# A change to a kernel

A Trainium2 kernel in raw Bass. Each change is traced through the code before it is run; then its result is given, and at the end why.

## The inputs

From the reference program:

~~~python
kernel_name = 'mk_conv_attn_hybrid_d2_conv_nchw128_c48a10'
~~~

The reference program's inputs, by name, type and shape:

~~~text
x: float32 [4, 128, 64, 64]
L0_conv_norm_w: float32 [128]
L0_conv_norm_b: float32 [128]
L0_conv_Wq: float32 [128, 128]
L0_conv_bq: float32 [128]
L0_conv_Wk: float32 [128, 128]
L0_conv_bk: float32 [128]
L0_conv_Wv: float32 [128, 128]
L0_conv_bv: float32 [128]
L0_conv_Wo: float32 [128, 128]
L0_conv_bo: float32 [128]
L1_attn_W_kv: float32 [2048, 128]
L1_attn_q_proj: float32 [8, 128]
L1_ffn_router_w: float32 [128, 8]
L1_ffn_router_b: float32 [8]
L1_ffn_expert_w: float32 [8, 128, 128]
L1_ffn_expert_b: float32 [8, 128]
~~~

## The kernel

This version passes the check below. Parts that the changes do not touch are left out, as marked.

~~~python
# ... lines 1 to 3 stand in the diff
F32 = mybir.dt.float32
F32R = mybir.dt.float32r
ALU = mybir.AluOpType
ACT = mybir.ActivationFunctionType
AX = mybir.AxisListType
ds = bass.ds
C = 128
# ... lines 11 to 17 stand in the diff
    QT = QB // C
    NB = N // QB
    KT = N // C
    CK = N // BANK
    GT = BANK // C
# ... lines 23 to 28 stand in the diff
    LEAD = KT + 4
    QRING = 3
    x_v = x.rearrange("b c h w -> b c (h w)")
    with ExitStack() as ctx:
        def sb(name, shape, dt=F32):
            return ctx.enter_context(nc.sbuf_tensor(name, shape, dt))
# ... lines 35 to 45 stand in the diff
        p_hi, p_lo = sb("p_hi", [C, RING, QB], F32R), sb("p_lo", [C, RING, QB], F32R)
# ... lines 47 to 53 stand in the diff
        bvo = sb("bvo", [C, 1])
        bn = sb("bn", [C, CK, 6])
# ... lines 56 to 59 left out
        epsc = sb("epsc", [C, 1])
# ... lines 61 to 64 left out
        rb_sb = sb("rb_sb", [C, 2, QB])
        inv_d = nc.dram_tensor("inverse_rows", (BLOCKS, C * QT), F32, kind="Internal").ap()
        def psum(name, shape):
# ... lines 68 to 74 stand in the diff
        gn_pe, gn_ln, gn_rs, h_done = sem("gn_pe"), sem("gn_ln"), sem("gn_rs"), sem("h_done")
        kp_pe, k_cp, k_cp32, k_diff, k_h, k_l = (sem(n) for n in ("kp_pe", "k_cp", "k_cp32", "k_diff", "k_h", "k_l"))
        vp_pe, v_h, v_l = sem("vp_pe"), sem("v_h"), sem("v_l")
        q_pe, q_h, q_l = sem("q_pe"), sem("q_h"), sem("q_l")
        m_pe, m_max, nm_done, sh_done = sem("m_pe"), sem("m_max"), sem("nm_done"), sem("sh_done")
        s_pe, exp_done, hi_done, lo_done, sum_done, pv_pe = (
            sem(n) for n in ("s_pe", "exp_done", "hi_done", "lo_done", "sum_done", "pv_pe"))
        den_pe, inv_done, inv_out, on_done, t_done = (
            sem(n) for n in ("den_pe", "inv_done", "inv_out", "on_done", "t_done"))
        rb_in = [sem(f"rb_in{i}") for i in range(2)]
        BN = CK + 3
        block = ctx.enter_context(nc.Block())
        def after(eng, s, count):
            if count > 0:
                eng.wait_ge(s, count)
# ... lines 90 to 108 left out
        def _(sp):
# ... lines 110 to 115 left out
            for b in range(B):
                if b + 1 < B:
                    sp.wait_ge(x_in, 32 * (b + 1))
                    after(sp, t_out, 16 * b * NB)
                    for c in range(2):
                        sp.dma_start(xb[:, (b + 1) % 2, c * N // 2:(c + 1) * N // 2],
# ... lines 122 to 127 stand in the diff
                    after(sp, on_done, n - 1)
# ... lines 129 to 135 stand in the diff
            nc.gpsimd.memset(gavg[:], float(GROUPS) / C).then_inc(const_a, 1)
            nc.gpsimd.memset(epsc[:], EPS).then_inc(const_b, 1)
            nc.gpsimd.memset(ones[:], 1.0).then_inc(const_b, 1)
# ... lines 139 to 158 left out
            def difference(c):
# ... lines 160 to 165 left out
                nc.gpsimd.tensor_tensor(kd[:, second], k32[:, c % 2, HALF:BANK], k32[:, c % 2, 0:HALF],
                                        ALU.subtract).then_inc(k_diff, 1)
            for c in range(CK):
                difference(c)
# ... lines 170 to 175 stand in the diff
                if g < TILES and wrapped(g, GT + 2) is not None:
                    key_low(*wrapped(g, GT + 2))
        @block.tensor
        def _(pe):
# ... lines 180 to 185 left out
            def project_q(n):
# ... lines 187 to 193 left out
                if n >= 2 and n % NB == 0:
                    pe.wait_ge(k_diff, (n // NB) * CK + 5)
                if n % NB == NB - 1:
                    after(pe, gn_step, (n // NB + 1) * 4 + 2 if n // NB + 1 < B else 0)
                if n >= 2 and n % NB == 1:
# ... lines 199 to 204 stand in the diff
                pe.wait_ge(h_done, b * CK + c + 1)
                if b == 0:
                    after(pe, k_cp32, c - 1)
                    dst = om_ps[:, c % 2, :]
# ... lines 209 to 218 left out
            def project_v(b, c):
# ... lines 220 to 223 left out
                else:
# ... lines 225 to 229 left out
                    if c >= 7:
                        pe.wait_ge(inv_done, n + 1)
                for i in range(GT):
# ... lines 233 to 238 stand in the diff
                if c == 0:
                    pe.wait_ge(q_h, n + 1)
                if i == 0 and sub == 0:
                    pe.wait_ge(k_cp, b * CK + chunk + 1)
# ... lines 243 to 273 left out
            def denominators(n):
                pe.wait_ge(sum_done, (n + 1) * KT)
                pe.wait_ge(q_l, min(n + 3, BLOCKS))
                if n % NB == NB - 1 and n + 1 < BLOCKS:
                    pe.wait_ge(v_l, (n // NB + 1) * CK + 7)
# ... lines 279 to 284 stand in the diff
            pe.wait_ge(w_in, 160)
            pe.wait_ge(const_b, 5)
            pe.transpose(om_ps[:, 0, 0:C], wv[:], ident[:]).then_inc(wt_pe, 1)
# ... lines 288 to 300 left out
            for g in range(TILES + LAG):
# ... lines 302 to 308 left out
                if g < TILES:
# ... lines 310 to 313 left out
                    if wrapped(g, 2 * GT) is not None:
                        project_v(*wrapped(g, 2 * GT))
                    if n and t == den_slot(i):
# ... lines 317 to 322 stand in the diff
        @block.scalar
        def _(act):
# ... lines 325 to 358 left out
            def high(g):
                act.wait_ge(exp_done, g + 1)
                after(act, pv_pe, g - RING + 1)
                nc.scalar.copy(p_hi[:, g % RING, :], pf[:, g % RING, :]).then_inc(hi_done, 1)
# ... lines 363 to 367 left out
            def normalise(b, c):
                act.wait_ge(gn_step, b * 4 + 4)
                if b:
# ... lines 371 to 376 stand in the diff
            act.wait_ge(wp_pe, 1)
            nc.scalar.copy(wvo[:], om_ps[:, 0, 0:C]).then_inc(wp_cp, 1)
# ... lines 379 to 389 left out
            for g in range(TILES + 1):
# ... lines 391 to 395 left out
                if g < TILES:
# ... lines 397 to 402 left out
                    if g and wrapped(g - 1, 2 * GT) is not None:
                        high_v(*wrapped(g - 1, 2 * GT))
                    if t == q_slot(i) + 1 and n + 2 < BLOCKS:
# ... lines 406 to 411 stand in the diff
                        if t >= KT - CK:
                            normalise(b + 1, t - (KT - CK))
        @block.vector
        def _(dve):
# ... lines 416 to 498 left out
            def scale_shift(b):
                dve.wait_ge(gn_rs, b + 1)
                nc.vector.tensor_tensor(ga[:], gst[:, 5:6], gnw, ALU.mult).then_inc(gn_tmp, 1)
                dve.wait_ge(gn_tmp, b * 2 + 2)
# ... lines 503 to 508 stand in the diff
            channel_moments(0)
# ... lines 510 to 521 left out
            for g in range(TILES + 1):
# ... lines 523 to 527 left out
                if g < TILES:
# ... lines 529 to 532 left out
                    if g and wrapped(g - 1, 2 * GT) is not None:
                        low_v(*wrapped(g - 1, 2 * GT))
                    if n and t == den_slot(i) + 1:
# ... lines 536 to 541 stand in the diff
                        moments(b + 1, 2 * (i - 1) + t // 20)
                    if i == NB - 3 and b + 1 < B:
# ... lines 544 to 547 left out
                        if t == 15:
# ... lines 549 to 555 stand in the diff
    E = router_w.shape[1]
    TOK = BANK
    SUPERS = N // TOK
    NBLK = B * SUPERS
    TT = TOK // C
    QUAD = 32
# ... lines 562 to 564 left out
    NP, NV, NX = 8, 9, 7
    HALF = HEADS // 2
    YP = HEADS + 1
    GATE = 22
    FAR = 1.0e30
# ... lines 570 to 576 stand in the diff
        def psum(name, shape):
# ... lines 578 to 601 stand in the diff
        sk = sb("sk", [C, HEADS, TOK])
        bq = sb("bq", [C, 3, HALF, TOK])
# ... lines 604 to 608 left out
        v_r, rs_r = sb("v_r", [C, TOK]), sb("rs_r", [C, TOK])
# ... lines 610 to 612 left out
        top1, top2, place1, place2, share, gap = (sb(n, [C, GRP]) for n in ("top1", "top2", "place1", "place2", "share", "gap"))
# ... lines 614 to 621 stand in the diff
        g_ps = psum("g_ps", [C, 2, BANK])
        mo_ps = psum("mo_ps", [C, BANK])
        st_ps = psum("st_ps", [C, BANK])
        tp_in = [sem(f"tp_in{i}") for i in range(NP)]
        tv_in = [sem(f"tv_in{i}") for i in range(NV)]
# ... lines 627 to 636 stand in the diff
        k_pe, k_act, s_pe = sem("k_pe"), sem("k_act"), sem("s_pe")
        m_dve, d_dve, e_act, u_dve, ri_dve, b_dve = (
            sem(n) for n in ("m_dve", "d_dve", "e_act", "u_dve", "ri_dve", "b_dve"))
# ... lines 640 to 647 left out
        def after(eng, s, count):
            if count > 0:
                eng.wait_ge(s, count)
# ... lines 651 to 669 left out
        def _(sp):
# ... lines 671 to 676 stand in the diff
                if i >= NV:
                    sp.wait_ge(t_out[i % NV], 16 * (i // NV))
                sp.dma_start(tv[:, i % NV, :], t_dram[:, b * N + s * TOK:b * N + (s + 1) * TOK]).then_inc(tv_in[i % NV], 16)
            def store(i):
                s, b, cols = place(i)
# ... lines 682 to 693 stand in the diff
                sp.wait_ge(b_dve, s + 1)
                for g in range(4):
                    sp.dma_start(rows_d[s, :, g, :], b_r[QUAD * g:QUAD * g + 2 * B, :]).then_inc(rows_out, 16)
            def weight_spread(i, j):
# ... lines 698 to 727 stand in the diff
                    store(f - 1)
# ... lines 729 to 744 left out
            for r in range(NV):
# ... lines 746 to 771 stand in the diff
            def low(i):
# ... lines 773 to 775 left out
            def add_head(v, h):
# ... lines 777 to 785 left out
                if h == HALF - 1 or h == HEADS - 1:
                    s, b, cols = place(v)
                    lo = h - (HALF - 1)
# ... lines 789 to 795 stand in the diff
                    if stage(k + 1) and h == 1:
# ... lines 797 to 802 left out
        def _(pe):
# ... lines 804 to 822 stand in the diff
                    mm = pe.matmul(st_ps[QUAD * b:QUAD * (b + 1), :], ez[:], sq[:, b, :], start=False, stop=True)
                mm.then_inc(lg_pe, 1)
            def turn_logits(s):
                pe.wait_ge(lg_act, s + 1)
                for c in range(TT):
                    mm = pe.transpose(st_ps[:, c * C:(c + 1) * C], l_sb[:, c * C:(c + 1) * C], ident[:])
# ... lines 829 to 844 left out
            def value(v, h):
# ... lines 846 to 848 left out
                project(v_ps[:, h % 2, :], h, 1, v).then_inc(v_pe, 1)
            def row_sums(k, half):
                s, b, cols = place(k)
# ... lines 852 to 857 stand in the diff
                    mm = pe.matmul(row_ps[QUAD * g:QUAD * (g + 1), :], qz[:, h, 7 - r:7 - r + QUAD], sk[:, h, :],
                                   start=(b == 0 and half == 0), stop=(b == B - 1 and half == 1))
# ... lines 860 to 868 left out
            def expert_bias(f):
                s, b, cols = place(f)
                after(pe, out_dve, f)
                pe.matmul(mo_ps[:], eb_hi[:, b, :], gt[:, s % 2, :], start=True, stop=False)
                pe.matmul(mo_ps[:], eb_lo[:, b, :], gt[:, s % 2, :], start=False, stop=False)
# ... lines 874 to 899 stand in the diff
                    if stage(f) and h == 0:
# ... lines 901 to 925 left out
        @block.scalar
# ... lines 927 to 944 stand in the diff
                after(act, v_pe, (i - NX + 1) * HEADS)
                nc.scalar.copy(xh[:, i % NX, :], xf[:]).then_inc(xh_act, 1)
# ... lines 947 to 952 left out
            def old_weight(v, h):
                q = 2 * v + h // HALF
                act.wait_ge(b_in[q % 3], 16 * (q // 3 + 1))
                after(act, y_pool, (v - 1) * YP + (HALF if h < HALF else YP))
                nc.scalar.activation(ay[:, h, :], bq[:, q % 3, h % HALF, :], ACT.Identity, bias=ones[:],
# ... lines 958 to 964 stand in the diff
                nc.scalar.copy(l_sb[:], st_ps[:]).then_inc(lg_act, 1)
# ... lines 966 to 968 left out
            def gate_scale(s):
                act.wait_ge(var2_dve, s + 1)
                after(act, gate, GATE * s)
                nc.scalar.activation(rst2[:], var2[:], ACT.Ln, bias=epsc[:]).then_inc(ln2_act, 1)
                act.wait_ge(ln2_act, s + 1)
                nc.scalar.activation(rst2[:], rst2[:], ACT.Exp, scale=-0.5).then_inc(rst2_act, 1)
# ... lines 975 to 1002 stand in the diff
                    if stage(v):
# ... lines 1004 to 1034 left out
                    if norm2_at(j, 2) is not None and h == 4:
                        s = norm2_at(j, 2)
                        act.wait_ge(gate, GATE * s + 15)
                        nc.scalar.activation(share[:], gap[:], ACT.Tanh, scale=0.5).then_inc(th_act, 1)
                    if norm2_at(j, 2) is not None and h == 7:
                        hold_gates(norm2_at(j, 2))
# ... lines 1041 to 1050 stand in the diff
                after(dve, d_dve, s)
                nc.vector.tensor_tensor_scan(m_r[:], row_ps[:], zeros[:], LOWEST if s == 0 else m_r[:, TOK - 1:TOK],
                                             ALU.max, ALU.add).then_inc(m_dve, 1)
# ... lines 1054 to 1097 left out
            def token_variance(s):
                x = turned()
                dve.wait_ge(msq2_act, s + 1)
                nc.vector.tensor_tensor(var2[:].unsqueeze(2), x[:, :, E + 1:E + 2], msq2[:].unsqueeze(2),
                                        ALU.subtract).then_inc(gate, 1)
                dve.wait_ge(gate, GATE * s + 1)
                nc.vector.tensor_scalar(var2[:], var2[:], 0.0, None, ALU.max).then_inc(var2_dve, 1)
            def gates(s, slot):
# ... lines 1106 to 1150 left out
                if slot == 6:
                    ready(20)
                    hi, lo = g32[:, :, 0:16], g32[:, :, 16:32]
# ... lines 1154 to 1177 stand in the diff
            for b in range(B):
                rows = slice(QUAD * b, QUAD * (b + 1))
                nc.vector.tensor_copy(eb_hi[rows, b, :], ebf[rows, :]).then_inc(cst0, 1)
            dve.wait_ge(cst0, 1 + B)
            for b in range(B):
# ... lines 1183 to 1189 stand in the diff
                v, f = j - V_LAG, j - F_LAG
# ... lines 1191 to 1222 left out
def hybrid_layers(nc, x, norm_w, norm_b, Wq, bq, Wk, bk, Wv, bv, Wo, bo, W_kv, q_proj, router_w, router_b,
# ... lines 1224 to 1231 stand in the diff
_OUTS = [((4, 128, 64, 64), 'float32')]
# ... lines 1233 to 1243 left out
    for i, (shape, dtype) in enumerate(_OUTS):
# ... lines 1245 to 1250 left out
~~~

## The check

Each version is built for the chip and then run in the instruction-level simulator with its race detector on. The run must end, and the outputs must be finite and agree with the reference within bounds. A version can fail by a data race, a semaphore race, a deadlock, NaN or inf, wrong values, a read of memory that it has not written, or a refusal by the build. The simulator fills memory that was never written with NaN and refuses most reads of bytes that still belong to an earlier tile.

## Change 1, to the kernel above

~~~diff
--- before.py
+++ after.py
@@ -1,3 +1,4 @@
+from collections import namedtuple
 from contextlib import ExitStack
 import concourse.bass as bass
 from concourse import mybir
@@ -11,7 +12,9 @@
 BANK = 512
 GROUPS = 32
 EPS = 1e-5
-def softmax_attention(nc, x, norm_w, norm_b, Wq, bq, Wk, bk, Wv, bv, Wo, bo, t_dram):
+Both = namedtuple("Both", "tp rb ident w ew rwz mc")
+def softmax_attention(nc, x, norm_w, norm_b, Wq, bq, Wk, bk, Wv, bv, Wo, bo, W_kv, router_w, expert_w, t_dram, rs_d,
+                      both, tok_out):
     B, _, H, W = x.shape
     N = H * W
     QB = BANK
@@ -23,6 +26,11 @@
     BLOCKS = B * NB
     TILES = BLOCKS * KT
     HALF = 2 * C
+    QUAD = 32
+    E = router_w.shape[1]
+    HEADS = W_kv.shape[0] // (2 * C)
+    W_AT, E_AT, L_AT = BLOCKS - 6, BLOCKS - 5, BLOCKS - 2
+    W_SLOTS = (5, 10, 15, 20)
     SCALE = float(C) ** -0.5
     LAG = 3
     RING = 4
@@ -35,11 +43,9 @@
         def sem(name):
             return ctx.enter_context(nc.semaphore(name))
         xb = sb("xb", [C, 2, N])
-        hn = sb("hn", [C, N])
-        kp = sb("kp", [C, N], F32R)
+        hn, k32 = both.tp[:].rearrange("p a n -> p (a n)"), both.rb
         kd = sb("kd", [C, N])
         kd_hi, kd_lo = sb("kd_hi", [C, N], F32R), sb("kd_lo", [C, N], F32R)
-        k32 = sb("k32", [C, 2, BANK])
         v_hi, v_lo = sb("v_hi", [C, KT, C], F32R), sb("v_lo", [C, KT, C], F32R)
         q_hi, q_lo = sb("q_hi", [C, QRING, QB], F32R), sb("q_lo", [C, QRING, QB], F32R)
         pf = sb("pf", [C, RING, QB])
@@ -47,7 +53,13 @@
         shift = sb("shift", [C, 2, QB], F32R)
         wq, wk, wv, wo = (sb(n, [C, C]) for n in ("wq", "wk", "wv", "wo"))
         wvo, wvT = sb("wvo", [C, C]), sb("wvT", [C, C])
-        ident, gavg = sb("ident", [C, C]), sb("gavg", [C, C])
+        ident, gavg, center = both.ident, sb("gavg", [C, C]), sb("center", [C, C])
+        kp, w_hi, w_lo = both.w, both.w[:, 0:4 * BANK], both.w[:, 4 * BANK:8 * BANK]
+        ew, rwz, mc = both.ew[:].rearrange("p e c -> p (e c)"), both.rwz, both.mc
+        rw, wsum = sb("rw", [C, router_w.shape[1]]), sb("wsum", [C, 2 * HEADS])
+        wkv = kd[:, 0:4 * BANK].rearrange("p (x c) -> p x c", c=C)
+        ewf, lsq = kd[:, 4 * BANK:6 * BANK], xb[:, 0, 0:4 * BANK].rearrange("p (b n) -> p b n", n=BANK)
+        v_r, rs_r = kd[:, 6 * BANK:7 * BANK], kd[:, 7 * BANK:8 * BANK]
         ones, ones_r = sb("ones0", [C, C]), sb("ones_r", [C, C], F32R)
         cols = sb("cols", [C, 6])
         gnw, gnb, bqc, bkc, bvc, boc = (cols[:, i:i + 1] for i in range(6))
@@ -68,7 +80,13 @@
             return ctx.enter_context(nc.psum_tensor(name, shape, F32))
         s_ps, m_ps, om_ps = psum("s_ps", [C, 2, BANK]), psum("m_ps", [C, 2, BANK]), psum("om_ps", [C, 2, BANK])
         sum_ps, pj_ps = psum("sum_ps", [C, BANK]), psum("pj_ps", [C, BANK])
-        w_in, x_in, t_out = sem("w_in"), sem("x_in"), sem("t_out")
+        w_in, x_in, t_out = sem("w_in"), sem("x_in"), tok_out
+        wkv_in, tp_in, rs_out, rb2_in = sem("wkv_in0"), sem("tp_in_first"), sem("rs_out0"), sem("rb_in_first")
+        cst, ctr, wsum_done, wc_done, wt_pe2, wt_hi, wt_lo = (
+            sem(n) for n in ("cst", "ctr", "wsum_done", "wc_done", "wt_pe2", "wt_hi0", "wt_lo0"))
+        ec_pe, ec_act, sqa_act, mean_pe, m2_act, sqmean_pe, diff_dve, var_dve, ln_act, rs_act = (
+            sem(n + "_0") for n in ("ec_pe", "ec_act", "sqa_act", "mean_pe", "m2_act", "sqmean_pe", "diff_dve", "var_dve",
+                                    "ln_act", "rs_act"))
         const_a, const_b = sem("const_a"), sem("const_b")
         wt_pe, wt_cp, wp_pe, wp_cp = sem("wt_pe"), sem("wt_cp"), sem("wp_pe"), sem("wp_cp")
         bn_done, gn_step, gn_tmp = sem("bn_done"), sem("gn_step"), sem("gn_tmp")
@@ -122,6 +140,24 @@
                                      x_v[b + 1, :, c * N // 2:(c + 1) * N // 2]).then_inc(x_in, 16)
                 for i in range(NB):
                     n = b * NB + i
+                    if n == W_AT - 1:
+                        sp.wait_ge(k_l, B * CK)
+                        sp.dma_start(wkv, W_kv.rearrange("(h d two) c -> d h two c", h=HEADS, two=2)).then_inc(wkv_in, 16)
+                        sp.dma_start(ewf.rearrange("p (e c) -> p e c", c=C), expert_w.rearrange("e c d -> c e d")).then_inc(wkv_in, 16)
+                        sp.dma_start(rw[:], router_w).then_inc(wkv_in, 16)
+                    if n == L_AT - 1:
+                        sp.wait_ge(q_pe, BLOCKS)
+                        sp.wait_ge(t_out, 16 * n)
+                        for m in range(2 * B):
+                            u, a = divmod(m, B)
+                            sp.dma_start(both.tp[:, m, :], t_dram[:, a * N + u * QB:a * N + (u + 1) * QB]).then_inc(tp_in, 16)
+                    if n == L_AT:
+                        sp.wait_ge(rs_act, 1)
+                        for a in range(B):
+                            sp.dma_start(rs_d[0, a:a + 1, :], rs_r[QUAD * a:QUAD * a + 1, :]).then_inc(rs_out, 16)
+                        sp.wait_ge(rs_out, 16 * B)
+                        for a in range(2):
+                            sp.dma_start(both.rb[:, a, :], rs_d[0, a:a + 1, :].to_broadcast([C, QB])).then_inc(rb2_in, 16)
                     sp.wait_ge(inv_done, n + 1)
                     sp.dma_start(inv_d[n].rearrange("(p i) -> p i", i=QT), rinv[:, n % 2, :]).then_inc(inv_out, 16)
                     sp.wait_ge(inv_out, 16 * (n + 1))
@@ -129,7 +165,8 @@
                     sp.dma_start(rb_sb[:, n % 2, :], inv_d[n:n + 1, :].to_broadcast([C, QB])).then_inc(rb_in[n % 2], 16)
                     sp.wait_ge(t_done, n + 1)
                     sp.dma_start(t_dram[:, n * QB:(n + 1) * QB], xb[:, b % 2, i * QB:(i + 1) * QB]).then_inc(t_out, 16)
-            sp.wait_ge(t_out, 16 * BLOCKS)
+            sp.wait_ge(tp_in, 16 * 2 * B)
+            sp.wait_ge(rb2_in, 32)
         @block.gpsimd
         def _(pool):
             nc.gpsimd.memset(ident[:], 0.0).then_inc(const_a, 1)
@@ -170,6 +207,8 @@
                 if c:
                     key_low(0, c - 1)
             key_low(0, CK - 1)
+            nc.gpsimd.memset(mc[:], 1.0 / C).then_inc(cst, 1)
+            nc.gpsimd.memset(rwz[:], 0.0).then_inc(cst, 1)
             for g in range(TILES + 1):
                 if g >= 1:
                     low(g - 1)
@@ -199,6 +238,8 @@
                     pe.wait_ge(v_l, (n // NB) * CK + 4)
                 if n >= 2 and n % NB == 2:
                     pe.wait_ge(v_l, (n // NB) * CK + (CK if n > NB else 6))
+                if n == E_AT + 2:
+                    pe.wait_ge(ec_act, 3)
                 s = n % NB
                 pe.matmul(pj_ps[:], wq[:], hn[:, s * QB:(s + 1) * QB], start=True, stop=True).then_inc(q_pe, 1)
             def project_k(b, c):
@@ -233,6 +274,39 @@
                     kt = c * GT + i
                     mm = pe.matmul(pj_ps[:, i * C:(i + 1) * C], hn[:, kt * C:(kt + 1) * C], wvo[:], start=True, stop=True)
                 mm.then_inc(vp_pe, 1)
+            def turn_weights(g):
+                pe.wait_ge(wc_done, g + 1)
+                if g == 0:
+                    pe.wait_ge(inv_done, BLOCKS - 1)
+                else:
+                    pe.wait_ge(wt_lo, g)
+                for i in range(GT):
+                    mm = pe.transpose(pj_ps[:, i * C:(i + 1) * C], wkv[:, g * GT + i, :], ident[:])
+                mm.then_inc(wt_pe2, 1)
+            def center_experts(g):
+                pe.wait_ge(ctr, 1)
+                pe.wait_ge(wkv_in, 48)
+                if g == 0:
+                    pe.wait_ge(inv_done, E_AT)
+                else:
+                    pe.wait_ge(ec_act, g)
+                if g < 2:
+                    pe.matmul(pj_ps[:], center[:], ewf[:, g * BANK:(g + 1) * BANK], start=True, stop=True).then_inc(ec_pe, 1)
+                else:
+                    pe.matmul(pj_ps[:, 0:E], center[:], rw[:], start=True, stop=True).then_inc(ec_pe, 1)
+            def token_means():
+                pe.wait_ge(tp_in, 16 * 2 * B)
+                pe.wait_ge(cst, 2)
+                pe.wait_ge(inv_done, L_AT)
+                for a in range(B):
+                    mm = pe.matmul(pj_ps[QUAD * a:QUAD * (a + 1), :], mc[:], both.tp[:, a, :], start=True, stop=True)
+                mm.then_inc(mean_pe, 1)
+            def token_square_means():
+                pe.wait_ge(m2_act, 1)
+                pe.wait_ge(sqa_act, B)
+                for a in range(B):
+                    mm = pe.matmul(pj_ps[QUAD * a:QUAD * (a + 1), :], mc[:], lsq[:, a, :], start=True, stop=True)
+                mm.then_inc(sqmean_pe, 1)
             def row_scores(j):
                 n, c, b, i = at(j)
                 chunk, sub = divmod(c, QT)
@@ -279,6 +353,10 @@
                 elif n % NB == NB - 2 and n // NB + 1 < B:
                     pe.wait_ge(k_diff, (n // NB + 2) * CK)
                 after(pe, inv_done, n)
+                if n == BLOCKS - 1:
+                    pe.wait_ge(wt_lo, 4)
+                if n == L_AT:
+                    pe.wait_ge(diff_dve, 1)
                 for i in range(QT):
                     mm = pe.matmul(pj_ps[:, i:i + 1], den[:, i * C:(i + 1) * C], ones[:, 0:1], start=True, stop=True)
                 mm.then_inc(den_pe, 1)
@@ -317,6 +395,14 @@
                         denominators(n - 1)
                     if t == q_slot(i) and n + 2 < BLOCKS:
                         project_q(n + 2)
+                    if n == BLOCKS - 1 and t - 2 in W_SLOTS:
+                        turn_weights(W_SLOTS.index(t - 2))
+                    if n == E_AT and t in (6, 9, 12):
+                        center_experts(t // 3 - 2)
+                    if n == L_AT and t == 5:
+                        token_means()
+                    if n == L_AT and t == 9:
+                        token_square_means()
                     if i == NB - 3 and t == 12 and b + 1 < B:
                         group_means(b + 1)
             denominators(BLOCKS - 1)
@@ -371,6 +457,31 @@
                     act.wait_ge(q_pe, b * NB)
                 nc.scalar.activation(hn[:, c * BANK:(c + 1) * BANK], xb[:, b % 2, c * BANK:(c + 1) * BANK], ACT.Identity,
                                      bias=gb[:], scale=ga[:]).then_inc(h_done, 1)
+            def high_weights(g):
+                act.wait_ge(wt_pe2, g + 1)
+                act.wait_ge(m_pe, TILES)
+                nc.scalar.copy(w_hi[:, g * BANK:(g + 1) * BANK], pj_ps[:]).then_inc(wt_hi, 1)
+            def hold_experts(g):
+                act.wait_ge(ec_pe, g + 1)
+                if g < 2:
+                    nc.scalar.copy(ew[:, g * BANK:(g + 1) * BANK], pj_ps[:]).then_inc(ec_act, 1)
+                else:
+                    act.wait_ge(cst, 2)
+                    nc.scalar.copy(rwz[:, 0:E], pj_ps[:, 0:E]).then_inc(ec_act, 1)
+            def square_tokens(a):
+                act.wait_ge(tp_in, 16 * 2 * B)
+                act.wait_ge(t_out, 16 * (B - 1) * NB)
+                nc.scalar.activation(lsq[:, a, :], both.tp[:, a, :], ACT.Square).then_inc(sqa_act, 1)
+            def square_of_means():
+                act.wait_ge(mean_pe, 1)
+                nc.scalar.activation(v_r, pj_ps[:], ACT.Square).then_inc(m2_act, 1)
+            def token_scale(part):
+                if part == 0:
+                    act.wait_ge(var_dve, 1)
+                    nc.scalar.activation(rs_r, v_r, ACT.Ln, bias=epsc[:]).then_inc(ln_act, 1)
+                else:
+                    act.wait_ge(ln_act, 1)
+                    nc.scalar.activation(rs_r, rs_r, ACT.Exp, scale=-0.5).then_inc(rs_act, 1)
             nc.scalar.preload_act_table_set("natural_log_exp_and_others")
             act.wait_ge(wt_pe, 1)
             nc.scalar.copy(wvT[:], om_ps[:, 0, 0:C]).then_inc(wt_cp, 1)
@@ -406,6 +517,16 @@
                         high_q(n + 2)
                     if t == 29 and n + 1 < BLOCKS:
                         shifts(n + 1)
+                    if n == BLOCKS - 1 and t - 3 in W_SLOTS:
+                        high_weights(W_SLOTS.index(t - 3))
+                    if n == E_AT and t in (7, 10, 13):
+                        hold_experts(t // 3 - 2)
+                    if n == L_AT and 4 <= t < 4 + B:
+                        square_tokens(t - 4)
+                    if n == L_AT and t == 8:
+                        square_of_means()
+                    if n == L_AT and t in (13, 15):
+                        token_scale(t // 15)
                     if i == NB - 3 and b + 1 < B:
                         if t == 14:
                             group_scale(b + 1)
@@ -503,6 +624,25 @@
                 nc.vector.tensor_tensor(gtmp[:], gst[:, 0:1], ga[:], ALU.mult).then_inc(bn_done, 1)
                 dve.wait_ge(bn_done, b * BN + BN)
                 nc.vector.tensor_tensor(gb[:], gnb, gtmp[:], ALU.subtract).then_inc(gn_step, 1)
+            def weight_sums(g):
+                dve.wait_ge(wkv_in, 48)
+                nc.vector.tensor_reduce(wsum[:, g * GT:(g + 1) * GT], wkv[:, g * GT:(g + 1) * GT, :], AX.X,
+                                        ALU.add).then_inc(wsum_done, 1)
+            def center_weights(g):
+                dve.wait_ge(wsum_done, g + 1)
+                part = wkv[:, g * GT:(g + 1) * GT, :]
+                nc.vector.scalar_tensor_tensor(out=part, in0=wsum[:, g * GT:(g + 1) * GT].unsqueeze(2).to_broadcast([C, GT, C]),
+                                               scalar=-1.0 / C, in1=part, op0=ALU.mult, op1=ALU.add).then_inc(wc_done, 1)
+            def low_weights(g):
+                dve.wait_ge(wt_hi, g + 1)
+                cols = slice(g * BANK, (g + 1) * BANK)
+                nc.vector.tensor_tensor(w_lo[:, cols], pj_ps[:], w_hi[:, cols].bitcast(F32), ALU.subtract).then_inc(wt_lo, 1)
+            def token_variance():
+                dve.wait_ge(sqmean_pe, 1)
+                dve.wait_ge(m2_act, 1)
+                nc.vector.tensor_tensor(v_r, pj_ps[:], v_r, ALU.subtract).then_inc(diff_dve, 1)
+                dve.wait_ge(diff_dve, 1)
+                nc.vector.tensor_scalar(v_r, v_r, 0.0, None, ALU.max).then_inc(var_dve, 1)
             dve.wait_ge(x_in, 32)
             for c in range(CK):
                 moments(0, c)
@@ -536,6 +676,16 @@
                         inverse(n - 1)
                     if n and t == 10:
                         finish(n - 1)
+                    if n == W_AT and t in W_SLOTS:
+                        weight_sums(W_SLOTS.index(t))
+                    if n == W_AT and t - 1 in W_SLOTS:
+                        center_weights(W_SLOTS.index(t - 1))
+                    if n == BLOCKS - 1 and t - 4 in W_SLOTS:
+                        low_weights(W_SLOTS.index(t - 4))
+                    if n == E_AT and t == 4:
+                        nc.vector.tensor_scalar(center[:], ident[:], -1.0 / C, None, ALU.add).then_inc(ctr, 1)
+                    if n == L_AT and t == 11:
+                        token_variance()
                     if t == q_slot(i) + 2 and n + 2 < BLOCKS:
                         low_q(n + 2)
                     if 1 <= i <= 4 and b + 1 < B and t in (12, 20):
@@ -549,7 +699,7 @@
                             scale_shift(b + 1)
             inverse(BLOCKS - 1)
             finish(BLOCKS - 1)
-def scan_attention_and_experts(nc, t_dram, W_kv, q_proj, router_w, router_b, expert_w, expert_b, out):
+def scan_attention_and_experts(nc, t_dram, rs_d, both, tok_out, q_proj, router_w, router_b, expert_b, out):
     B, _, H, W = out.shape
     N = H * W
     HEADS = q_proj.shape[0]
@@ -570,7 +720,6 @@
     LOWEST = -3.0e38
     out_v = out.rearrange("b c h w -> b c (h w)")
     rows_d = nc.dram_tensor("weight_rows", (SUPERS, B * 2, HALF, TOK), F32, kind="Internal").ap()
-    rs_d = nc.dram_tensor("norm_rows", (SUPERS, B, TOK), F32, kind="Internal").ap()
     with ExitStack() as ctx:
         def sb(name, shape, dt=F32):
             return ctx.enter_context(nc.sbuf_tensor(name, shape, dt))
@@ -578,24 +727,20 @@
             return ctx.enter_context(nc.psum_tensor(name, shape, F32))
         def sem(name):
             return ctx.enter_context(nc.semaphore(name))
-        w_hi, w_lo = sb("w_hi", [C, HEADS, 2, C], F32R), sb("w_lo", [C, HEADS, 2, C], F32R)
-        ew = sb("ew", [C, E, C])
+        w_hi, w_lo = (both.w[:, 4 * BANK * k:4 * BANK * (k + 1)].rearrange("p (h w c) -> p h w c", h=HEADS, w=2) for k in range(2))
+        ew, tp, rb = both.ew, both.tp, both.rb
+        rwz, mc, ident = both.rwz, both.mc, both.ident
         ebf = sb("ebf", [C, C])
         eb_hi, eb_lo = sb("eb_hi", [C, B, C], F32R), sb("eb_lo", [C, B, C], F32R)
         qcol = sb("qcol", [C, HEADS])
         qz = sb("qz", [C, HEADS, QUAD + 7])
-        rw = sb("rw", [C, E])
-        rwz, ez, mc = sb("rwz", [C, QUAD]), sb("ez", [C, QUAD]), sb("mc", [C, QUAD])
+        ez = sb("ez", [C, QUAD])
         rbias = sb("rbias", [C, E])
-        ident, center = sb("ident1", [C, C]), sb("center", [C, C])
         sel = sb("sel", [C, B, E], F32R)
         late = sb("late", [C, E])
         zeros = sb("zeros", [C, TOK])
         epsc, ones = sb("epsc1", [C, 1]), sb("ones", [C, 1])
-        wsum = sb("wsum", [C, 2 * HEADS])
-        tp = sb("tp", [C, NP, TOK])
         tv = sb("tv", [C, NV, TOK])
-        rb = sb("rb", [C, 2, TOK])
         xf = sb("xf", [C, TOK])
         xh, xl = sb("xh", [C, NX, TOK], F32R), sb("xl", [C, NX, TOK], F32R)
         sq = sb("sq", [C, B, TOK])
@@ -614,8 +759,6 @@
         pick1, pick2 = sb("pick1", [C, GRP, E]), sb("pick2", [C, GRP, E])
         g32 = sb("g32", [C, GRP, QUAD])
         gt = sb("gt", [C, 2, TOK], F32R)
-        wkv = bq[:, 0, :, :].rearrange("p h n -> p (h n)").rearrange("p (x c) -> p x c", c=C)
-        ewf = bq[:, 1, 0:2, :].rearrange("p h n -> p (h n)")
         v_ps = psum("v_ps", [C, 2, BANK])
         k_ps = psum("k_ps", [C, BANK])
         row_ps = psum("row_ps", [C, BANK])
@@ -627,10 +770,8 @@
         t_out = [sem(f"t_out{i}") for i in range(NV)]
         b_in = [sem(f"b_in{i}") for i in range(3)]
         rb_in = [sem(f"rb_in{i}") for i in range(2)]
-        wkv_in, ew_in, w_in, rows_out, rs_out = (sem(n) for n in ("wkv_in", "ew_in", "w_in", "rows_out", "rs_out"))
+        w_in, rows_out, rs_out = (sem(n) for n in ("w_in", "rows_out", "rs_out"))
         cst0, cst1, cst2, cst3 = (sem(n) for n in ("cst0", "cst1", "cst2", "cst3"))
-        wc_dve, wt_pe, wt_hi, wt_lo = (sem(n) for n in ("wc_dve", "wt_pe", "wt_hi", "wt_lo"))
-        ec_pe, ec_act = sem("ec_pe"), sem("ec_act")
         sqa_act, mean_pe, m2_act, sqmean_pe, diff_dve, var_dve, ln_act, rs_act = (
             sem(n) for n in ("sqa_act", "mean_pe", "m2_act", "sqmean_pe", "diff_dve", "var_dve", "ln_act", "rs_act"))
         xf_pool, xh_act, xl_pool = sem("xf_pool"), sem("xh_act"), sem("xl_pool")
@@ -671,6 +812,8 @@
             def load_p(i):
                 s, b, cols = place(i)
                 after(sp, xf_pool, i - NP + 1)
+                if i == NBLK - 1:
+                    sp.wait_ge(tok_out, 16 * NBLK)
                 sp.dma_start(tp[:, i % NP, :], t_dram[:, b * N + s * TOK:b * N + (s + 1) * TOK]).then_inc(tp_in[i % NP], 16)
             def load_v(i):
                 s, b, cols = place(i)
@@ -682,12 +825,12 @@
                 sp.wait_ge(out_dve, i + 1)
                 sp.dma_start(out_v[b, :, cols], tv[:, i % NV, :]).then_inc(t_out[i % NV], 16)
             def norm_rows(s):
-                sp.wait_ge(rs_act, s + 1)
+                sp.wait_ge(rs_act, s)
                 for b in range(B):
                     sp.dma_start(rs_d[s, b:b + 1, :], rs_r[QUAD * b:QUAD * b + 1, :]).then_inc(rs_out, 16)
             def norm_spread(i):
                 s, b, cols = place(i)
-                sp.wait_ge(rs_out, 16 * B * (s + 1))
+                after(sp, rs_out, 16 * B * s)
                 after(sp, xf_pool, i - 1)
                 sp.dma_start(rb[:, i % 2, :], rs_d[s, b:b + 1, :].to_broadcast([C, TOK])).then_inc(rb_in[i % 2], 16)
             def weight_rows(s):
@@ -698,30 +841,17 @@
                 s, b, cols = place(i)
                 q = 2 * i + j
                 sp.wait_ge(rows_out, 64 * (s + 1))
-                if q < 3:
-                    sp.wait_ge(wt_pe, HALF)
-                    sp.wait_ge(ec_pe, 2)
-                else:
+                if q >= 3:
                     sp.wait_ge(z_dve, HALF * (q - 2))
                     sp.wait_ge(a_act, HALF * (q - 2))
                 src = rows_d[s, 2 * b + j:2 * b + j + 1, :, :].rearrange("o g n -> o (g n)")
                 sp.dma_start(bq[:, q % 3, :, :].rearrange("p g n -> p (g n)"),
                              src.to_broadcast([C, HALF * TOK])).then_inc(b_in[q % 3], 16)
-            for i in range(B):
-                load_p(i)
-            sp.dma_start(wkv, W_kv.rearrange("(h d two) c -> d h two c", h=HEADS, two=2)).then_inc(wkv_in, 16)
-            sp.dma_start(ewf.rearrange("p (e c) -> p e c", c=C), expert_w.rearrange("e c d -> c e d")).then_inc(ew_in, 16)
             sp.dma_start(qcol[:], q_proj.rearrange("h d -> d h"), allow_slow_non_contiguous=True).then_inc(w_in, 16)
-            sp.dma_start(rw[:], router_w).then_inc(w_in, 16)
             sp.dma_start(rbias[:], router_b.rearrange("(o e) -> o e", o=1).to_broadcast([C, E])).then_inc(w_in, 16)
             sp.wait_ge(cst0, 1)
             for r in range(8):
                 sp.dma_start(ebf[16 * r + E:16 * r + 2 * E, :], expert_b).then_inc(w_in, 16)
-            for i in range(B, NP):
-                load_p(i)
-            norm_rows(0)
-            norm_spread(0)
-            norm_spread(1)
             for j in range(STEPS + 1):
                 k, v, f = j, j - V_LAG, j - F_LAG
                 if stage(f - 1):
@@ -746,26 +876,9 @@
                 sp.wait_ge(t_out[r], 16 * len(range(r, NBLK, NV)))
         @block.gpsimd
         def _(pool):
-            nc.gpsimd.memset(ebf[:], 0.0).then_inc(cst0, 1)
-            nc.gpsimd.memset(mc[:], 1.0 / C).then_inc(cst1, 1)
-            nc.gpsimd.memset(epsc[:], EPS).then_inc(cst1, 1)
-            nc.gpsimd.memset(ident[:], 0.0).then_inc(cst1, 1)
-            nc.gpsimd.memset(late[:], 1.0).then_inc(cst1, 1)
-            nc.gpsimd.memset(ones[:], 1.0).then_inc(cst1, 1)
-            pool.wait_ge(cst1, 5)
-            nc.gpsimd.affine_select(out=ident[:], in_=ident[:], compare_op=ALU.not_equal, fill=1.0, base=0,
-                                    pattern=[[-1, C]], channel_multiplier=1).then_inc(cst2, 1)
-            for e in range(E):
-                nc.gpsimd.memset(late[:, e:e + 1], float(E - e))
-            nc.gpsimd.memset(zeros[:], 0.0).then_inc(cst2, 1)
-            nc.gpsimd.memset(qz[:], 0.0).then_inc(cst2, 1)
-            nc.gpsimd.memset(rwz[:], 0.0).then_inc(cst2, 1)
-            nc.gpsimd.memset(ez[:], 0.0).then_inc(cst2, 1)
-            nc.gpsimd.memset(eb_hi[:].bitcast(F32), 0.0).then_inc(cst2, 1)
-            nc.gpsimd.memset(eb_lo[:].bitcast(F32), 0.0).then_inc(cst2, 1)
             def scaled(i):
-                pool.wait_ge(tp_in[i % NP], 16 * (i // NP + 1))
-                pool.wait_ge(rb_in[i % 2], 16 * (i // 2 + 1))
+                after(pool, tp_in[i % NP], 16 * (i // NP))
+                after(pool, rb_in[i % 2], 16 * (i // 2))
                 after(pool, xh_act, i)
                 after(pool, xl_pool, i)
                 nc.gpsimd.tensor_tensor(xf[:], tp[:, i % NP, :], rb[:, i % 2, :], ALU.mult).then_inc(xf_pool, 1)
@@ -789,7 +902,19 @@
                     nc.gpsimd.tensor_copy(carry[:, b, lo:h + 1],
                                           ay[:, lo:h + 1, TOK - 1:TOK].rearrange("p h o -> p (h o)")).then_inc(y_pool, 1)
             scaled(0)
+            nc.gpsimd.memset(ebf[:], 0.0).then_inc(cst0, 1)
             low(0)
+            nc.gpsimd.memset(epsc[:], EPS).then_inc(cst1, 1)
+            nc.gpsimd.memset(late[:], 1.0).then_inc(cst1, 1)
+            nc.gpsimd.memset(ones[:], 1.0).then_inc(cst1, 1)
+            pool.wait_ge(cst1, 3)
+            for e in range(E):
+                nc.gpsimd.memset(late[:, e:e + 1], float(E - e))
+            nc.gpsimd.memset(zeros[:], 0.0).then_inc(cst2, 1)
+            nc.gpsimd.memset(qz[:], 0.0).then_inc(cst2, 1)
+            nc.gpsimd.memset(ez[:], 0.0).then_inc(cst2, 1)
+            nc.gpsimd.memset(eb_hi[:].bitcast(F32), 0.0).then_inc(cst2, 1)
+            nc.gpsimd.memset(eb_lo[:].bitcast(F32), 0.0).then_inc(cst2, 1)
             for j in range(STEPS):
                 k, v = j, j - V_LAG
                 for h in range(HEADS):
@@ -804,19 +929,21 @@
             def mean(s):
                 for b in range(B):
                     i = s * B + b
-                    pe.wait_ge(tp_in[i % NP], 16 * (i // NP + 1))
+                    after(pe, tp_in[i % NP], 16 * (i // NP))
                     mm = pe.matmul(st_ps[QUAD * b:QUAD * (b + 1), :], mc[:], tp[:, i % NP, :], start=True, stop=True)
                 mm.then_inc(mean_pe, 1)
             def square_mean(s):
-                pe.wait_ge(m2_act, s + 1)
-                pe.wait_ge(sqa_act, B * (s + 1))
+                pe.wait_ge(m2_act, s)
+                pe.wait_ge(sqa_act, B * s)
                 for b in range(B):
                     mm = pe.matmul(st_ps[QUAD * b:QUAD * (b + 1), :], mc[:], sq[:, b, :], start=True, stop=True)
                 mm.then_inc(sqmean_pe, 1)
             def logits(s):
                 pe.wait_ge(sqb_act, B * (s + 1))
                 pe.wait_ge(t2_dve, B * (s + 1))
-                after(pe, var_dve, min(s + 4, SUPERS))
+                pe.wait_ge(var_dve, min(s + 3, SUPERS - 1))
+                if s == 0:
+                    pe.wait_ge(cst3, 5)
                 for b in range(B):
                     pe.matmul(st_ps[QUAD * b:QUAD * (b + 1), :], rwz[:], tv[:, (s * B + b) % NV, :], start=True, stop=False)
                 for b in range(B):
@@ -852,6 +979,8 @@
                 pe.wait_ge(k_act, k * HEADS + HALF * (half + 1))
                 if b == 0 and half == 0:
                     after(pe, d_dve, s)
+                if k == 0 and half == 0:
+                    pe.wait_ge(cst3, 1)
                 for g in range(4):
                     h = HALF * half + g
                     r = half + 2 * b
@@ -874,26 +1003,6 @@
             def expert(f, e):
                 pe.wait_ge(xg_dve, f * E + e + 1)
                 pe.matmul(mo_ps[:], ew[:, e, :], xg[:, e % 3, :], start=False, stop=(e == E - 1)).then_inc(x_pe, 1)
-            pe.wait_ge(cst1, 5)
-            mean(0)
-            square_mean(0)
-            pe.wait_ge(cst2, 7)
-            pe.wait_ge(wc_dve, 3)
-            for g in range(HALF):
-                dst = v_ps if g < 2 else g_ps
-                for i in range(TT):
-                    mm = pe.transpose(dst[:, g % 2, i * C:(i + 1) * C], wkv[:, g * TT + i, :], ident[:])
-                mm.then_inc(wt_pe, 1)
-            pe.wait_ge(ew_in, 16)
-            pe.wait_ge(w_in, 16 * 11)
-            pe.wait_ge(cst3, 1)
-            pe.matmul(k_ps[:], center[:], ewf[:, 0:BANK], start=True, stop=True).then_inc(ec_pe, 1)
-            pe.matmul(mo_ps[:], center[:], ewf[:, BANK:2 * BANK], start=True, stop=True).then_inc(ec_pe, 1)
-            pe.wait_ge(var_dve, 1)
-            pe.matmul(st_ps[:, 0:E], center[:], rw[:], start=True, stop=True).then_inc(ec_pe, 1)
-            pe.wait_ge(wt_lo, HALF)
-            pe.wait_ge(ec_act, 3)
-            pe.wait_ge(cst3, 6)
             for j in range(STEPS):
                 k, v, f = j, j - V_LAG, j - F_LAG
                 for h in range(HEADS):
@@ -927,18 +1036,20 @@
         def _(act):
             def square_in(s, b):
                 i = s * B + b
-                act.wait_ge(tp_in[i % NP], 16 * (i // NP + 1))
+                after(act, tp_in[i % NP], 16 * (i // NP))
                 after(act, lg_pe, min(s - 3, SUPERS))
                 nc.scalar.activation(sq[:, b, :], tp[:, i % NP, :], ACT.Square).then_inc(sqa_act, 1)
             def square_of_mean(s):
-                act.wait_ge(mean_pe, s + 1)
-                after(act, var_dve, s)
+                act.wait_ge(mean_pe, s)
+                after(act, var_dve, s - 1)
                 nc.scalar.activation(v_r[:], st_ps[:], ACT.Square).then_inc(m2_act, 1)
             def norm_scale(s):
-                act.wait_ge(var_dve, s + 1)
-                after(act, rs_out, 16 * B * s)
+                act.wait_ge(var_dve, s)
+                after(act, rs_out, 16 * B * (s - 1))
+                if s == 1:
+                    act.wait_ge(cst1, 3)
                 nc.scalar.activation(rs_r[:], v_r[:], ACT.Ln, bias=epsc[:]).then_inc(ln_act, 1)
-                act.wait_ge(ln_act, s + 1)
+                act.wait_ge(ln_act, s)
                 nc.scalar.activation(rs_r[:], rs_r[:], ACT.Exp, scale=-0.5).then_inc(rs_act, 1)
             def high(i):
                 act.wait_ge(xf_pool, i + 1)
@@ -958,7 +1069,7 @@
                                      scale=-1.0).then_inc(a_act, 1)
             def square_out(s, b):
                 act.wait_ge(t2_dve, s * B + b + 1)
-                act.wait_ge(sqmean_pe, min(s + 4, SUPERS))
+                act.wait_ge(sqmean_pe, min(s + 3, SUPERS - 1))
                 nc.scalar.activation(sq[:, b, :], tv[:, (s * B + b) % NV, :], ACT.Square).then_inc(sqb_act, 1)
             def hold_logits(s):
                 act.wait_ge(lg_pe, s + 1)
@@ -975,28 +1086,8 @@
             def hold_gates(s):
                 act.wait_ge(gt_pe, s + 1)
                 nc.scalar.copy(gt[:, s % 2, :], st_ps[:]).then_inc(gt_act, 1)
-            nc.scalar.preload_act_table_set("natural_log_exp_and_others")
-            act.wait_ge(cst1, 5)
-            for b in range(B):
-                square_in(0, b)
-            square_of_mean(0)
-            norm_scale(0)
             nc.scalar.preload_act_table_set("silu_and_others")
-            for g in range(HALF):
-                act.wait_ge(wt_pe, g + 1)
-                src = v_ps if g < 2 else g_ps
-                nc.scalar.copy(w_hi[:].rearrange("p h w c -> p (h w c)")[:, g * BANK:(g + 1) * BANK],
-                               src[:, g % 2, :]).then_inc(wt_hi, 1)
-                if g == 1:
-                    high(0)
-            ewv = ew[:].rearrange("p e c -> p (e c)")
-            act.wait_ge(ec_pe, 1)
-            nc.scalar.copy(ewv[:, 0:BANK], k_ps[:]).then_inc(ec_act, 1)
-            act.wait_ge(ec_pe, 2)
-            nc.scalar.copy(ewv[:, BANK:2 * BANK], mo_ps[:]).then_inc(ec_act, 1)
-            act.wait_ge(ec_pe, 3)
-            act.wait_ge(cst2, 7)
-            nc.scalar.copy(rwz[:, 0:E], st_ps[:, 0:E]).then_inc(ec_act, 1)
+            high(0)
             for j in range(STEPS):
                 k, v, f = j, j - V_LAG, j - F_LAG
                 for h in range(HEADS):
@@ -1041,10 +1132,10 @@
         @block.vector
         def _(dve):
             def variance(s):
-                dve.wait_ge(sqmean_pe, s + 1)
-                dve.wait_ge(m2_act, s + 1)
+                dve.wait_ge(sqmean_pe, s)
+                dve.wait_ge(m2_act, s)
                 nc.vector.tensor_tensor(v_r[:], st_ps[:], v_r[:], ALU.subtract).then_inc(diff_dve, 1)
-                dve.wait_ge(diff_dve, s + 1)
+                dve.wait_ge(diff_dve, s)
                 nc.vector.tensor_scalar(v_r[:], v_r[:], 0.0, None, ALU.max).then_inc(var_dve, 1)
             def maxima(s):
                 dve.wait_ge(s_pe, s + 1)
@@ -1154,24 +1245,8 @@
                     nc.vector.tensor_copy(hi.bitcast(F32R), x[:, :, 0:2 * E]).then_inc(gate, 1)
                     ready(21)
                     nc.vector.tensor_tensor(lo, x[:, :, 0:2 * E], hi, ALU.subtract).then_inc(gate, 1)
-            dve.wait_ge(wkv_in, 16)
-            nc.vector.tensor_reduce(wsum[:], wkv, AX.X, ALU.add).then_inc(wc_dve, 1)
-            dve.wait_ge(wc_dve, 1)
-            nc.vector.tensor_scalar(wsum[:], wsum[:], -1.0 / C, None, ALU.mult).then_inc(wc_dve, 1)
-            dve.wait_ge(wc_dve, 2)
-            nc.vector.tensor_tensor(wkv, wkv, wsum[:].unsqueeze(2).to_broadcast([C, 2 * HEADS, C]),
-                                    ALU.add).then_inc(wc_dve, 1)
-            dve.wait_ge(cst2, 7)
-            nc.vector.tensor_scalar(center[:], ident[:], -1.0 / C, None, ALU.add).then_inc(cst3, 1)
-            variance(0)
-            for g in range(HALF):
-                dve.wait_ge(wt_hi, g + 1)
-                cols = slice(g * BANK, (g + 1) * BANK)
-                src = v_ps if g < 2 else g_ps
-                nc.vector.tensor_tensor(w_lo[:].rearrange("p h w c -> p (h w c)")[:, cols], src[:, g % 2, :],
-                                        w_hi[:].rearrange("p h w c -> p (h w c)")[:, cols].bitcast(F32),
-                                        ALU.subtract).then_inc(wt_lo, 1)
-            dve.wait_ge(w_in, 16 * 11)
+            dve.wait_ge(cst2, 5)
+            dve.wait_ge(w_in, 16 * 10)
             nc.vector.tensor_copy(qz[:, :, 7:8].rearrange("p h o -> p (h o)"), qcol[:]).then_inc(cst3, 1)
             idv = ident[:].rearrange("p (b two x) -> p b two x", b=B, two=2)
             nc.vector.tensor_tensor(sel[:], idv[:, :, 0, 0:E], idv[:, :, 1, 0:E], ALU.add).then_inc(cst3, 1)
@@ -1183,7 +1258,6 @@
                 rows = slice(QUAD * b, QUAD * (b + 1))
                 mm = nc.vector.tensor_tensor(eb_lo[rows, b, :], ebf[rows, :], eb_hi[rows, b, :].bitcast(F32), ALU.subtract)
             mm.then_inc(cst3, 1)
-            dve.wait_ge(ec_act, 3)
             nc.vector.tensor_copy(rwz[:, E:E + 1], mc[:, 0:1]).then_inc(cst3, 1)
             nc.vector.tensor_copy(ez[:, E + 1:E + 2], mc[:, 0:1]).then_inc(cst3, 1)
             for j in range(STEPS + 1):
@@ -1224,8 +1298,18 @@
                   expert_w, expert_b, out):
     B, _, H, W = x.shape
     t_dram = nc.dram_tensor("tokens", (C, B * H * W), F32, kind="Internal").ap()
-    softmax_attention(nc, x, norm_w, norm_b, Wq, bq, Wk, bk, Wv, bv, Wo, bo, t_dram)
-    scan_attention_and_experts(nc, t_dram, W_kv, q_proj, router_w, router_b, expert_w, expert_b, out)
+    rs_d = nc.dram_tensor("norm_rows", (H * W // BANK, B, BANK), F32, kind="Internal").ap()
+    with ExitStack() as ctx:
+        def sb(name, shape, dt=F32):
+            return ctx.enter_context(nc.sbuf_tensor(name, shape, dt))
+        experts = router_w.shape[1]
+        both = Both(tp=sb("tp", [C, 8, BANK]), rb=sb("rb", [C, 2, BANK]), ident=sb("ident", [C, C]),
+                    w=sb("w_both", [C, H * W], F32R),
+                    ew=sb("ew", [C, experts, C]), rwz=sb("rwz", [C, 32]), mc=sb("mc", [C, 32]))
+        tok_out = ctx.enter_context(nc.semaphore("tok_out"))
+        softmax_attention(nc, x, norm_w, norm_b, Wq, bq, Wk, bk, Wv, bv, Wo, bo, W_kv, router_w, expert_w, t_dram, rs_d,
+                          both, tok_out)
+        scan_attention_and_experts(nc, t_dram, rs_d, both, tok_out, q_proj, router_w, router_b, expert_b, out)
 _INS = ['x', 'L0_conv_norm_w', 'L0_conv_norm_b', 'L0_conv_Wq', 'L0_conv_bq', 'L0_conv_Wk', 'L0_conv_bk',
         'L0_conv_Wv', 'L0_conv_bv', 'L0_conv_Wo', 'L0_conv_bo', 'L1_attn_W_kv', 'L1_attn_q_proj',
         'L1_ffn_router_w', 'L1_ffn_router_b', 'L1_ffn_expert_w', 'L1_ffn_expert_b']
~~~

### Trace

1. The diff in order.
   - Header: a `Both` tuple and longer signatures.
   - Attention constants: W_AT, E_AT and L_AT are 26, 27 and 30, from B=4, NB=8, BLOCKS=32. `hn`, `k32`, `kp` become views of `both.tp`, `both.rb`, `both.w`. `wkv`, `ewf`, `v_r`, `rs_r` are cut from `kd`, and `lsq` from `xb[:, 0]`.
   - Semaphores: `t_out` becomes the shared `tok_out`; a set of new names is added.
   - sync: loads at n=25, 29 and 30; the closing wait is replaced.
   - gpsimd: `mc` and `rwz` memsets.
   - tensor: four helpers on `pj_ps`, with extra waits.
   - scalar and vector: the matching evacuations, sums, variance.
   - Second stage: its set-up is removed, counts drop by one superblock, and `load_p` gains a `tok_out` wait at i=31.
   - Wrapper: allocates `both`, `rs_d`, `tok_out`.

2. Weight load over `kd`. Could the DMA overwrite keys still being split? SP at n=25 does `sp.wait_ge(k_l, B * CK)`, that is 32, the last `key_low` of the last batch. Three DMAs then give `wkv_in` 48, and both readers wait for 48. The columns are disjoint: 0–2047 `wkv`, 2048–3071 `ewf`, 3072–3583 `v_r`, 3584–4095 `rs_r`. Closed by k_l.

3. `both.w` under `kp`. `high_weights(0)` waits `wt_pe2` 1 and `m_pe` TILES, so the row-score matmuls that read `kp` are complete before columns 0–2047 are rewritten. `low_weights` waits `wt_hi` g+1, which follows that, before writing 2048–4095. Both outputs have dtype F32R; PSUM is read as one operand only. Closed.

4. `pj_ps` at block 27. Could the next projection land on an unread expert product? `center_experts(0)` waits `inv_done` 27, g=1 waits `ec_act` 1, g=2 waits `ec_act` 2, and `project_q(29)` waits `ec_act` 3. At block 30, `token_means` waits `inv_done` 30, the square means wait `m2_act` 1, and `denominators(30)` waits `diff_dve` 1. At block 31, `turn_weights(0)` waits `inv_done` 31, later ones `wt_lo` g, and `denominators(31)` waits `wt_lo` 4. The bank is handed on each time. The body of `den_slot` is left out; the `finish` call at t == 10 agrees with an early slot, so no cycle is shown.

5. Token load. `both.tp` lies over `hn`. SP at n=29 waits `q_pe` 32, the last projection from hn, then `t_out` 464 = 16·29, with exactly 29 stores issued. So stores 0 to 28 are known to have landed. The eight loads read blocks 0, 8, 16, 24 and 1, 9, 17, 25, all under 29. `square_tokens` waits `tp_in` 128, which follows that, and `t_out` 384, already true, so `lsq` over `xb[:, 0]` (batch 2, blocks 16–23) is safe. SP at n=30 waits `rs_act` 1, produced at t=15 of block 30 from loads already issued at n=29; no cycle.

6. Second-stage counts. `cst2` now has zeros, qz, ez, eb_hi, eb_lo: 5, as waited. `w_in` has qcol, rbias and eight expert-bias loads: 10, as waited. `cst3` has qz, sel, eb_lo, rwz, ez: 5, as `logits(0)` waits. `rb_in`: scaled(2) waits 16·(2//2)=16, the first spread of the new semaphore; scaled(0) relies on `rb2_in` 32 at the end of the first stage. `norm_scale(1)` waits `cst1` 3 for `epsc`. `square_mean(1)` waits `m2_act` 1 and `sqa_act` 4. Consistent.

7. The removed line: `sp.wait_ge(t_out, 16 * BLOCKS)`. It ended the first stage with all 32 token stores complete. Now SP waits only `tp_in` 128 and `rb2_in` 32. Which stores stay open? The last printed `t_out` wait is the 464 at n=29, so stores 29, 30 and 31 are only issued. The Trainium skill's DMA page says completion is not FIFO per issuing engine and that two DMAs on one queue are ordered only by a completion semaphore. `rb2_in` says nothing about these stores.

8. Does the new wait catch the DRAM side? `load_p(i)` reads block b·8+s with i = 4s+b. Middle trip i=23: s=5, b=3, block 29, no `tok_out` wait. i=27: s=6, b=3, block 30, no wait. i=31: block 31, and `sp.wait_ge(tok_out, 16 * NBLK)` is 512. Only the last read is covered; `load_p(23)` and `load_p(27)` read `t_dram` columns written by stores 29 and 30 with no wait on their increments. `tok_out` is a new name, so no unchanged line of the second stage can wait on it. The waits on `xf_pool` concern the `tp` slot, not these stores.

9. The SBUF side. Stores 29–31 read `xb[:, 1, 2560:4096]`. `xb` is the first tensor printed for the attention, 32768 bytes per partition, released with its ExitStack. In bytes from its base, store 29 reads 26624–28672, store 30 28672–30720, store 31 30720–32768. If the second stage allocates from the same base in the printed order, then ebf 512, eb_hi and eb_lo 4096, qcol 32, qz 1248, ez 128, rbias 32, sel 128, late 32, zeros 2048, epsc and ones 8 reach 8264. `tv` (9·2048) reaches 26696, `xf` 28744, and `xh` begins at 28744, up to small padding. So `xf` lies on stores 29 and 30, `xh` slot 0 on stores 30 and 31, slot 1 mostly on store 31.

10. Is there a wait before those writes? `scaled(0)` is Pool's first second-stage instruction; for i=0 all four `after` counts are 0, so it writes `xf` with no wait. `high(0)` waits only `xf_pool` 1, then writes `xh` slot 0. Neither mentions `tok_out`. An engine barrier between the blocks, if one is there, orders engine streams; SP reaches its end with the stores merely issued. The skill states that only the full semaphore increment shows that a DMA has finished.

11. Weighing. The bank hand-offs, the aliases and the shifted counts close. What remains is the dropped completion of the last token stores: their reads of `xb` against early writes of the second stage to reused bytes, and stores 29 and 30 against later loads of `t_dram`. By timing the values would probably be right, since the stores are short, but nothing orders the accesses. The forecast is a data race, found near the start of the second stage, unless the block's end itself waits for outstanding DMAs, which the printed lines do not show.

Verdict before the run: it fails with a data race (chance of passing: 27 in 100).

### Result

The version failed with a data race.

~~~text
RaceCondition: Single-core race (core 0)
WRITE(xh) without proper synchronization with prior op READ(xb) that updates tok_out to 512, but this WRITE only waited on tok_out >= 496. The prior op is SDMA packets on HWDGE queue of SP (qSPDynamicHW) engines 0,1,2,3,4,5,6,7,8,9,10,11,12,13,14,15 (#130 on engine 0).
Prior Instruction I-318 :  SP DMACopy wait:S[t_done]>=32 out=[dt.float32@tokens_set+15872:[[16384, 128], [1, 512]]] in=[dt.float32@xb_set+7680:[[8192, 128], [1, 512]]] queue=qSPDynamicHW mode=Copy oob_is_err=True cce_op=AluOpType.bypass single_packet=False ant_dge_precooked=True  update:S[tok_out]+=16
Current Instruction I-34076 : ACT TensorCopy wait:S[xf_pool]>=1 out=[dt.float32r@xh_set:[[3584, 128], [1, 512]]] in=[dt.float32@xf_set:[[512, 128], [1, 512]]]  update:S[xh_act]++1
~~~

## Trying a fix

Steps 7, 9 and 10 found it. I-318 is store 31: `tok_out` 512, `xb` offset 7680. I-34076 is `high(0)` writing `xh` with only `xf_pool` 1 and `tok_out` 496 established. The repair restores the lost 512 before any second-stage engine reuses `xb`.

~~~diff
--- before.py
+++ after.py
@@ -166,4 +166,5 @@
                     sp.wait_ge(t_done, n + 1)
                     sp.dma_start(t_dram[:, n * QB:(n + 1) * QB], xb[:, b % 2, i * QB:(i + 1) * QB]).then_inc(t_out, 16)
+            sp.wait_ge(t_out, 16 * BLOCKS)
             sp.wait_ge(tp_in, 16 * 2 * B)
             sp.wait_ge(rb2_in, 32)
~~~

All 32 token stores now finish before SP ends the first block, so both the reused bytes of `xb` and the later loads of `t_dram` are ordered, as before the change. The count 512 is reached without any second-stage action, so no cycle arises. The early token and norm loads stay. The remaining risk is a second-stage count whose callers are left out, such as those of `mean` and `variance`, which the first fault may have hidden. Chance of passing: 83 in 100.

The patched version passed the check.

The run confirms only that the first stage ending at 512 passes the check; the patched version was not run on a chip. It cures the race for every reader and writer in the second stage. It gives up the overlap of the last store's completion with that stage's start, while the early loads stay. The wait `sp.wait_ge(tok_out, 16 * NBLK)` in `load_p` can no longer hold anything back and could be removed.

## Why change 1 failed

The rule that decides the case is in the Trainium skill's DMA page: the full semaphore increment shows that a DMA has finished, and the increment of a later DMA lands after the earlier writes of each engine that it uses. Nothing that `high(0)` is ordered after gives either for store 31, so that store may still be reading its source in SBUF. Before the change, the closing `sp.wait_ge(t_out, 16 * BLOCKS)` protected both sides: the bytes of `xb` and the columns of `t_dram`.

A chip has the same unguarded overlap: ACT could overwrite bytes that the store has yet to read, giving wrong tokens. Whether timing would expose it was not run.

The trace in hindsight. Step 7 decided it, with steps 9 and 10 reaching the very pair: by step 9's sum `xh` slot 0 covers 28744–30792 and store 31 starts at 30720, an overlap of 72 bytes. Step 9 assumed the base address; the message bears out that the two tensors overlap.

Step 7 is false in "stores 29, 30 and 31 are only issued": the message credits 496, so only store 31 was open to ACT. Step 10 repeats it in "the stores merely issued": its `xf` write, which by step 9 lies only on stores 29 and 30, drew no report.

Step 8's second fault, `load_p(23)` and `load_p(27)` "with no wait on their increments", likely falls too. The n=31 DMA from `rinv` into `inv_d` follows store 30 on the same queue, and SP waits for `inv_out` 512 before it issues store 31. If both use all 16 engines, that full count lands after store 30's writes. That both use all 16 is inferred from their 128 partitions. Step 11 repeats the fault for stores 29 and 30. By the same inference `rb2_in` 32, whose loads are queued after store 29, would cover that store, against step 7's "says nothing about these stores". The patched version has 512 before both loads in any case.

To carry over. When a stage's closing wait on a DMA store's semaphore is removed or moved to a later reader of the destination, check the source side too: who next writes the SBUF bytes the store still reads, and whether that engine is ordered after the store's full count, or after the full count of a later DMA on the same queue that is known to use all of the store's engines.
